# A change to a kernel

A Trainium2 kernel in raw Bass. Each change is traced through the code before it is run; then its result is given, and at the end why.

## The inputs

From the reference program:

~~~python
kernel_name = 'mk_gnn_resnorm_d1_gnn_r32_957e03'
_drawn_inputs = setup_inputs
def setup_inputs(seed: int=0):
    np.random.seed(seed)
    _w = jnp.asarray
    def _rec_inputs():
        import jax
        import jax.numpy as jnp
        _gk = jax.random.key(seed)
        x = -0.000202 + 1 * jax.random.normal(jax.random.fold_in(_gk, 1), (50000, 128), jnp.float32)
        src = jax.random.randint(jax.random.fold_in(_gk, 2), (50000,), 0, 50000, jnp.int32)
        dst = jnp.minimum((50000 * jax.random.uniform(jax.random.fold_in(_gk, 3), (50000,)) ** 2.0).astype(jnp.int32), 49999)
        _o = jnp.argsort(dst, stable=True)
        src = src[_o]
        dst = dst[_o]
        edge_weight = jax.random.uniform(jax.random.fold_in(_gk, 12), (50000,), jnp.float32, 0.0, 0.999998)
        return (x, src, dst, edge_weight)
    x, src, dst, edge_weight = _rec_inputs()
    def _L0_gnn_setup():
        import jax, jax.numpy as jnp
        import numpy as np
        N, E, H = (50000, 25000, 128)
        LN_EPS = 1e-05
        def layer_norm(x, gamma, beta):
            mu = jnp.mean(x, axis=-1, keepdims=True)
            var = jnp.mean((x - mu) ** 2, axis=-1, keepdims=True)
            return (x - mu) * jax.lax.rsqrt(var + LN_EPS) * gamma + beta
        key = jax.random.key(seed)
        ks = jax.random.split(key, 8)
        sc = 1.0 / np.sqrt(2 * H)
        return {'x': jax.random.normal(ks[0], (N, H), dtype=jnp.float32), 'edge_index': jax.random.randint(ks[1], (2, E), 0, N, dtype=jnp.int64), 'edge_weights': jax.random.uniform(ks[2], (E,), dtype=jnp.float32), 'msg_w': jax.random.normal(ks[3], (2 * H, H), dtype=jnp.float32) * sc, 'msg_b': jnp.zeros((H,), jnp.float32), 'msg_g': jnp.ones((H,), jnp.float32), 'msg_beta': jnp.zeros((H,), jnp.float32), 'upd_w': jax.random.normal(ks[4], (2 * H, H), dtype=jnp.float32) * sc, 'upd_b': jnp.zeros((H,), jnp.float32), 'upd_g': jnp.ones((H,), jnp.float32), 'upd_beta': jnp.zeros((H,), jnp.float32), 'gate_w': jax.random.normal(ks[5], (H, 1), dtype=jnp.float32) / np.sqrt(H), 'gate_b': jnp.zeros((1,), jnp.float32)}
    _L0_gnn_all = _L0_gnn_setup()
    _L0_gnn_in = {k: v for k, v in _L0_gnn_all.items() if k in ('msg_w', 'msg_b', 'msg_g', 'msg_beta', 'upd_w', 'upd_b', 'upd_g', 'upd_beta', 'gate_w', 'gate_b')}
    del _L0_gnn_all
    return {'x': x, 'src': src, 'dst': dst, 'edge_weight': edge_weight, 'L0_gnn_msg_w': _L0_gnn_in['msg_w'], 'L0_gnn_msg_b': _L0_gnn_in['msg_b'], 'L0_gnn_msg_g': _L0_gnn_in['msg_g'], 'L0_gnn_msg_beta': _L0_gnn_in['msg_beta'], 'L0_gnn_upd_w': _L0_gnn_in['upd_w'], 'L0_gnn_upd_b': _L0_gnn_in['upd_b'], 'L0_gnn_upd_g': _L0_gnn_in['upd_g'], 'L0_gnn_upd_beta': _L0_gnn_in['upd_beta'], 'L0_gnn_gate_w': _L0_gnn_in['gate_w'], 'L0_gnn_gate_b': _L0_gnn_in['gate_b']}
def setup_inputs(seed=0):
    import zlib
    import numpy as np
    out = dict(_drawn_inputs(seed))
    spreads = {'L0_gnn_msg_b': (0.0, 0.8),
     'L0_gnn_msg_g': (1.0, 0.6),
     'L0_gnn_msg_beta': (0.0, 0.8),
     'L0_gnn_upd_b': (0.0, 0.1),
     'L0_gnn_upd_g': (1.0, 0.2),
     'L0_gnn_upd_beta': (0.0, 0.297)}
    factors = {}
    for name, (base, spread) in spreads.items():
        noise = np.random.default_rng([zlib.crc32(name.encode()), seed]).standard_normal(out[name].shape)
        drawn = base * np.exp(spread * noise) if base else spread * noise
        out[name] = jnp.asarray(drawn.astype(out[name].dtype))
    for name, factor in factors.items():
        out[name] = (out[name] * factor).astype(out[name].dtype)
    return out
~~~

## The kernel

This version passes the check below. Parts that the changes do not touch are left out, as marked.

~~~python
import numpy as np
import concourse.bass as bass
from concourse import mybir
from contextlib import ExitStack
P = 128
F32 = mybir.dt.float32
BF16 = mybir.dt.bfloat16
I32 = mybir.dt.int32
ALU = mybir.AluOpType
ACT = mybir.ActivationFunctionType
AX = mybir.AxisListType
EPS = 1e-5
COUNT_EPS = 1e-8
def build(nc, x, src, dst, edge_w, msg_w, msg_b, msg_g, msg_beta, upd_w, upd_b, upd_g, upd_beta, gate_w, gate_b, out):
    N, H = x.shape
    E = src.shape[0]
    assert H == P
    BODY = 8
    PAIRS = BODY // 2
    BODIES = -(-E // (P * BODY))
    TILES = BODIES * BODY
    BE = P * BODY
    REST = E - (BODIES - 1) * BE
    LAG = 7
    ROW = H + 1
    SPACE = P * TILES
    TROWS = SPACE + BE
    assert SPACE >= N + P and 0 < REST <= BE and BE == 1024
    LATER = 1.0 / 1024
    ZC = 16
    ZROWS = TROWS // (P * ZC)
    assert ZROWS * P * ZC == TROWS
    GT = 8
    GN = GT * P
    GROUPS = -(-N // GN)
    assert GROUPS == BODIES
    UT = 2
    UNITS = PAIRS * GROUPS
    DELAY = 2 * PAIRS
    PEELED = 5
    XRING = 8
    DEPTH = 9
    table = nc.dram_tensor("table", [TROWS, ROW], F32).ap()
    ctx = ExitStack()
    with ctx:
        def sb(name, shape, dt=F32):
            return ctx.enter_context(nc.sbuf_tensor(name, shape, dt))
        def sem(name):
            return ctx.enter_context(nc.semaphore(name))
        ident = sb("ident", [P, P])
        order = sb("order", [P, P])
        ones3 = sb("ones3", [3, P], BF16)
        zeros = sb("zeros", [P, ZROWS * ROW])
        eps_c = sb("eps_c", [P, 1])
# ... lines 55 to 61 left out
        gate_w_b = sb("gate_w_b", [P, H])
# ... lines 63 to 93 left out
        xT = sb("xT", [P, 2, 4 * P])
        same = sb("same", [P, 4, P])
        dup = sb("dup", [P, BODY])
        pick = sb("pick", [P, BODY])
        scat_i = sb("scat_i", [P, BODY], I32)
        sumsq = sb("sumsq", [P, BODY])
        std = sb("std", [P, BODY])
        rstd = sb("rstd", [P, BODY])
        junk = sb("junk", [P, 2, P])
        z = sb("z", [P, 4, P])
        em = sb("em", [P, 4, P])
        stage = sb("stage", [P, BODY, ROW])
        x_early = sb("x_early", [P, 2, GT, H])
        dot_junk = sb("dot_junk", [P, GT, H])
        dots = sb("dots", [P, 2, GT])
        gates = sb("gates", [P, GROUPS * GT])
        xg = sb("xg", [P, XRING, UT, H])
        tg = sb("tg", [P, XRING, UT, ROW])
        cnt = sb("cnt", [P, 4, 3, UT])
        mg = sb("mg", [P, 4, UT, H])
        nT = sb("nT", [P, 2, 2 * UT, P])
        hg = sb("hg", [P, 4, UT, H])
        yg = sb("yg", [P, 4, UT, H])
        og = sb("og", [P, 4, UT, H])
        nsq = sb("nsq", [P, UT, H])
# ... lines 119 to 127 left out
        psum = ctx.enter_context(nc.psum_tensor("psum", [P, 8, 512], F32))
# ... lines 129 to 150 left out
        rstd_made = sem("rstd_made")
        z_made = sem("z_made")
        em_made = sem("em_made")
        summed = sem("summed")
        staged = sem("staged")
        scattered = sem("scattered")
        zeroed = [sem(f"zeroed{i}") for i in range(2)]
        raw_f = sem("raw_f")
        turned = sem("turned")
        tabled = sem("tabled")
        redo_ready = sem("redo_ready")
        redo_summed = sem("redo_summed")
        early_loaded = [sem(f"early_loaded{i}") for i in range(2)]
        padded = sem("padded")
        dots_made = sem("dots_made")
        gates_made = sem("gates_made")
        unit_loaded = [sem(f"unit_loaded{i}") for i in range(XRING)]
        cnt_step = sem("cnt_step")
        scale_ready = sem("scale_ready")
        mean_made = sem("mean_made")
        n_transposed = sem("n_transposed")
        n_xT = sem("n_xT")
        n_y = sem("n_y")
        n_squared = sem("n_squared")
        n_std = sem("n_std")
# ... lines 176 to 179 left out
        n_sum = sem("n_sum")
# ... lines 181 to 187 left out
        def await_next(eng, sem, count, due, by):
            if isinstance(count, int):
                eng.wait_ge(sem, count)
            else:
                eng.wait_ge(sem, due)
                eng.reg_add(due, due, by)
        def bodies(eng, body, turn=None):
            for i in range(PEELED):
                body(i, i % 2)
            with eng.Fori(0, (BODIES - PEELED) // 2) as h:
                body(2 * h + PEELED, 1)
                body(2 * h + (PEELED + 1), 0)
        def tail(turn):
            for j in range(PAIRS * BODIES - DELAY, UNITS + DEPTH):
                turn(j, j % XRING)
        def once_more(eng, unit, prepare=None, finish=None):
            eng.wait_ge(redo_ready, 4)
            flag = eng.value_load(redo[0:1, 0:1])
            with eng.If(flag > 0):
                if prepare:
                    prepare()
                with eng.Fori(0, GROUPS // 2) as h:
                    for a in range(2):
                        for k in range(PAIRS):
                            s = (PAIRS * (GROUPS + a) + k) % XRING
                            unit(2 * PAIRS * h + (UNITS + PAIRS * a + k), s, 2 * h + a)
                for k in range(PAIRS):
                    unit(2 * UNITS - PAIRS + k, (2 * UNITS - PAIRS + k) % XRING, GROUPS - 1)
                if finish:
                    finish()
        def there(n):
            return not isinstance(n, int) or 0 <= n < UNITS
        def reused(n, ring):
            return not isinstance(n, int) or n >= ring
        def filled_to(n, slot, ring, by):
            return by // ring * (n - slot) + by
        def unit_rows(a, base, kk):
            return a[bass.ds(base, GN), :].rearrange("(p c h) n -> p c (h n)", c=PAIRS, h=UT)[:, kk, :]
        @block.sync
        def _(sp):
            zview = table.rearrange("(p c r) n -> p c (r n)", c=ZC, r=ZROWS)
            def zero(c):
                if c >= 2:
                    sp.wait_ge(zeroed[c % 2], 16 * (c // 2))
                sp.dma_start(zview[:, c, :], zeros[:, :]).then_inc(zeroed[c % 2], 16)
            sp.wait_ge(filled, 1)
            zero(0)
            sp.wait_ge(padded, 2)
            for t, a in ((src_raw, src), (dst_raw, dst)):
                sp.dma_start(t[0:BODIES - 1, :], a[0:E - REST].rearrange("(b e) -> b e", e=BE)).then_inc(loaded_idx, 16)
                sp.dma_start(t[BODIES - 1:BODIES, 0:REST], a[E - REST:E].rearrange("(b e) -> b e", b=1)).then_inc(loaded_idx, 16)
            sp.wait_ge(padded, 3)
            sp.dma_start(raw3[0:BODIES - 1, 2, :], edge_w[0:E - REST].rearrange("(b e) -> b e", e=BE)).then_inc(loaded_idx, 16)
            sp.dma_start(raw3[BODIES - 1:BODIES, 2, 0:REST], edge_w[E - REST:E].rearrange("(b e) -> b e", b=1)).then_inc(loaded_idx, 16)
            def base_of(m):
                if isinstance(m, int):
                    return max(N - GN * (m + 1), 0)
                return sp.snap(m * -GN + (N - GN))
            def load_early(m, a, base):
                if not isinstance(m, int) or m >= 2:
                    sp.wait_ge(dots_made, GT * (m - 1))
                sp.dma_start(x_early[:, a, :, :].rearrange("p t n -> p (t n)"),
                             x[bass.ds(base, GN), :].rearrange("(p t) n -> p (t n)", t=GT)).then_inc(early_loaded[a], 16)
            def load(n, q, table_base, base, scattered_to=None):
                if reused(n, XRING):
                    used = n - 7 if isinstance(n, int) else sp.snap(n - 7)
                if q % PAIRS == 0 and scattered_to is not None:
                    sp.wait_ge(scattered, scattered_to)
                if reused(n, XRING):
                    sp.wait_ge(n_sum, used)
                sp.dma_start(tg[:, q, :, :].rearrange("p t n -> p (t n)"), unit_rows(table, table_base, q % PAIRS)).then_inc(unit_loaded[q], 16)
                sp.dma_start(xg[:, q, :, :].rearrange("p t n -> p (t n)"), unit_rows(x, base, q % PAIRS)).then_inc(unit_loaded[q], 16)
            def last_stores(n):
                for c in range(n - 4, n):
                    sp.wait_ge(stored[c % 4], filled_to(c, c % 4, 4, 16))
            def store(n, q, last, base):
                sp.wait_ge(o_done, n + 1)
                if last and q % PAIRS == 0:
                    last_stores(n)
                sp.dma_start(unit_rows(out, base, q % PAIRS),
                             og[:, q % 4, :, :].rearrange("p t n -> p (t n)")).then_inc(stored[q % 4], 16)
            def turn(j, q, i, bases):
                if there(j):
                    if q % PAIRS == 0 and not (isinstance(j, int) and j in (0, UNITS - PAIRS)):
                        sp.reg_sub(table_row, table_row, table_step)
                    last = isinstance(j, int) and j >= UNITS - PAIRS
                    load(j, q, table_last if last else sp.snap(table_row), bases[0], 16 * BODY * (i - 1))
                if there(j - 9):
                    back = 5 if q % PAIRS == 0 else 4
                    store(j - 9, (q - 9) % XRING, isinstance(i, int) and i - back == GROUPS - 1, bases[back - 3])
            load_early(0, 0, base_of(0))
            for c in range(1, ZC):
                zero(c)
            load_early(1, 1, base_of(1))
            sp.wait_ge(redo_ready, 4)
            table_row = sp.alloc_register("table_row")
            sp.reg_mov(table_row, sp.value_load(redo[0:1, 1:2], min_val=0, max_val=SPACE))
            table_step = sp.value_load(redo[0:1, 2:3], min_val=0, max_val=GN)
            table_last = sp.value_load(redo[0:1, 3:4], min_val=0, max_val=SPACE)
            def body(i, a):
                bases = base_of(i - 2), base_of(i - 4), base_of(i - 5), base_of(i + 1)
                for k in range(PAIRS):
                    turn(PAIRS * i + (k - DELAY), (PAIRS * a + k) % XRING, i, bases)
                    if k == 0 and (not isinstance(i, int) or 1 <= i < GROUPS - 1):
                        load_early(i + 1, 1 - a, bases[3])
            for i in range(PEELED):
                body(i, i % 2)
            with sp.Fori(0, (BODIES - PEELED) // 2 - 1) as h:
                body(2 * h + PEELED, 1)
                body(2 * h + (PEELED + 1), 0)
            for i in range(BODIES - 2, BODIES):
                body(i, i % 2)
            tail(lambda j, q: turn(j, q, j // PAIRS + 2, (base_of(j // PAIRS), base_of(j // PAIRS - 2), base_of(j // PAIRS - 3))))
            last_stores(UNITS)
            def unit(n, q, m):
                if q % PAIRS == 0:
                    again[0] = base_of(m)
                load(n, q, again[0], again[0])
                store(n, q, isinstance(m, int), again[0])
            again = [None]
            once_more(sp, unit, finish=lambda: last_stores(2 * UNITS))
        @block.gpsimd
        def _(pool):
            slot_used = pool.alloc_register("slot_used")
            before = pool.alloc_register("before")
            pool.reg_mov(slot_used, BODY * PEELED - BODY + 1)
            pool.reg_mov(before, 16 * (BODY * PEELED - LAG))
            nc.gpsimd.memset(src_raw[:, :], 0).then_inc(padded, 1)
            nc.gpsimd.memset(dst_raw[:, :], N + P - 1).then_inc(padded, 1)
            nc.gpsimd.memset(raw3[:, 2, :], 0.0).then_inc(padded, 1)
            nc.gpsimd.memset(reverse[:, :], 0.0).then_inc(consts, 1)
            nc.gpsimd.memset(ident[:, :], 0.0).then_inc(consts, 1)
            nc.gpsimd.memset(order[:, :], 1.0).then_inc(consts, 1)
            pool.wait_ge(consts, 3)
            nc.gpsimd.affine_select(out=reverse[:, :], in_=reverse[:, :], compare_op=ALU.not_equal, fill=1.0,
                                    base=1 - BODIES, pattern=[[1, BODIES]], channel_multiplier=1).then_inc(consts, 1)
            nc.gpsimd.affine_select(out=ident[:, :], in_=ident[:, :], compare_op=ALU.not_equal, fill=1.0,
                                    base=0, pattern=[[-1, P]], channel_multiplier=1).then_inc(consts, 1)
            nc.gpsimd.affine_select(out=order[:, :], in_=order[:, :], compare_op=ALU.is_ge, fill=LATER,
                                    base=0, pattern=[[1, P]], channel_multiplier=-1).then_inc(consts, 1)
            nc.gpsimd.iota(spare_row[:, :], pattern=[[0, 1]], base=N, channel_multiplier=1,
                           allow_small_or_imprecise_dtypes=True).then_inc(consts, 1)
            nc.gpsimd.iota(bound_t[:, :].rearrange("p (m u) -> p m u", u=BODY), pattern=[[-GN, BODIES], [0, BODY]],
                           base=N, channel_multiplier=0, allow_small_or_imprecise_dtypes=True).then_inc(consts, 1)
            def gather(i, u):
                first = isinstance(i, int) and i == 0
                if u % 4 == 0:
                    pool.wait_ge(idx_staged, 2 * i + (u // 4 + 1))
                if not first:
                    await_next(pool, transposed, BODY * i + (u - BODY + 1), slot_used, 1)
                for j, idx in ((0, src_i), (1, dst_i)):
                    nc.gpsimd.indirect_dma_start(
                        rows[:, u, j, :], None, x, bass.IndirectOffsetOnAxis(ap=idx[:, u:u + 1], axis=0)
                    ).then_inc(gathered[u], 16)
            def scatter(i, u):
                pool.wait_ge(staged, PAIRS * i + (u // 2 + 1))
                pool.wait_ge(scat_ready, 2 * (PAIRS * i + (u // 2 + 1)))
                if isinstance(i, int) and i == 0 and u == 0:
                    for z in zeroed:
                        pool.wait_ge(z, 16 * ZC // 2)
                else:
                    await_next(pool, scattered, 16 * (BODY * i + u), before, 16)
                nc.gpsimd.indirect_dma_start(
                    table, bass.IndirectOffsetOnAxis(ap=scat_i[:, u:u + 1], axis=0), stage[:, u, :], None,
                    compute_op=ALU.add).then_inc(scattered, 16)
            def body(i, a):
                for u in range(BODY):
                    if u >= LAG:
                        scatter(i, u - LAG)
                    elif not isinstance(i, int) or i > 0:
                        scatter(i - 1, u - LAG + BODY)
                    gather(i, u)
            bodies(pool, body)
            for u in range(BODY - LAG, BODY):
                scatter(BODIES - 1, u)
        @block.tensor
        def _(pe):
# ... lines 365 to 379 left out
            def transposes(i, k, a):
# ... lines 381 to 391 left out
                for h in range(2):
                    u = 2 * k + h
                    pe.wait_ge(gathered[u], 32 * i + 32)
                    for j in range(2):
                        last = nc.tensor.transpose(XTb[:, (2 * h + j) * P:(2 * h + j + 1) * P], rows[:, u, j, :], ident[:, :])
                    last.then_inc(transposed, 1)
            def products(i, k):
                s = PAIRS * i + k
                b = k % 2
                pe.wait_ge(xT_ready, s + 1)
                if not (isinstance(s, int) and s == 0):
                    pe.wait_ge(z_made, 2 * s)
                for h in range(2):
                    o = Yb[:, h * 2 * H:(h + 1) * 2 * H]
                    nc.tensor.matmul(o, ones3[:, :], bias3_m[:, :], start=True, stop=False)
                    nc.tensor.matmul(o, xT[:, b, 2 * h * P:(2 * h + 1) * P], msg_wg[:, 0, :], start=False, stop=False)
                    last = nc.tensor.matmul(o, xT[:, b, (2 * h + 1) * P:(2 * h + 2) * P], msg_wg[:, 1, :], start=False, stop=True)
                last.then_inc(y_ready, 1)
            def sums(s, b):
                pe.wait_ge(em_made, 2 * s + 2)
                if not isinstance(s, int) or s >= 1:
                    pe.wait_ge(staged, s)
                for h in range(2):
                    q = 2 * b + h
                    last = nc.tensor.matmul(Ab[:, h * P:(h + 1) * P], same[:, q, :], em[:, q, :], start=True, stop=True)
                last.then_inc(summed, 1)
            def unit_transposes(n, q):
                pe.wait_ge(unit_loaded[q], filled_to(n, q, XRING, 32))
                pe.wait_ge(mean_made, n + 1)
                if reused(n, 2):
                    pe.wait_ge(n_xT, n - 1)
                for t in range(UT):
                    nc.tensor.transpose(XTn[q % 2][:, 2 * t * P:(2 * t + 1) * P], xg[:, q, t, :], ident[:, :])
                    last = nc.tensor.transpose(XTn[q % 2][:, (2 * t + 1) * P:(2 * t + 2) * P], mg[:, q % 4, t, :], ident[:, :])
                last.then_inc(n_transposed, 1)
            def unit_products(n, q):
                pe.wait_ge(n_xT, n + 1)
                if reused(n, 2):
                    pe.wait_ge(n_z, n - 1)
                for t in range(UT):
                    o = Yn[q % 2][:, t * 2 * H:(t + 1) * 2 * H]
                    nc.tensor.matmul(o, ones3[:, :], bias3_u[:, :], start=True, stop=False)
                    nc.tensor.matmul(o, nT[:, q % 2, 2 * t, :], upd_wg[:, 0, :], start=False, stop=False)
                    last = nc.tensor.matmul(o, nT[:, q % 2, 2 * t + 1, :], upd_wg[:, 1, :], start=False, stop=True)
                last.then_inc(n_y, 1)
            def body(i, a):
                for k in range(PAIRS):
                    n = PAIRS * i + (k - DELAY - 3)
                    q = (PAIRS * a + k - 3) % XRING
                    transposes(i, k, a)
                    if there(n):
                        unit_transposes(n, q)
                    if not (isinstance(i, int) and i == 0 and k == 0):
                        sums(PAIRS * i + (k - 1), (k - 1) % 2)
                    products(i, k)
                    if there(n):
                        unit_products(n, q)
            bodies(pe, body)
            sums(PAIRS * BODIES - 1, 1)
            def unit(n, q, m=None):
                unit_transposes(n, q)
                unit_products(n, q)
            def turn(j, q):
                if there(j - 3):
                    unit(j - 3, (q - 3) % XRING)
            tail(turn)
            once_more(pe, unit)
        @block.scalar
        def _(act):
            act.dma_start(msg_raw[:, :, :], msg_w.rearrange("(a p) n -> p a n", p=P)).then_inc(loaded_w, 16)
            act.dma_start(upd_raw[:, :, :], upd_w.rearrange("(a p) n -> p a n", p=P)).then_inc(loaded_w, 16)
            act.dma_start(gate_w_b[:, :], gate_w.rearrange("n a -> a n").broadcast_to([P, H])).then_inc(loaded_w, 16)
            for j, (g, b) in enumerate(((msg_g, msg_beta), (upd_g, upd_beta))):
                act.dma_start(gains[:, j, :], g.rearrange("(a n) -> a n", a=1).broadcast_to([P, H])).then_inc(loaded_w, 16)
                act.dma_start(betas[:, j, :], b.rearrange("(a n) -> a n", a=1).broadcast_to([P, H])).then_inc(loaded_w, 16)
            act.dma_start(bias_raw[:, 0, :], msg_b.rearrange("(a n) -> a n", a=1)).then_inc(loaded_w, 16)
            act.dma_start(bias_raw[:, 1, :], upd_b.rearrange("(a n) -> a n", a=1)).then_inc(loaded_w, 16)
            act.dma_start(gate_b_b[:, :], gate_b.rearrange("(a n) -> a n", a=1).broadcast_to([P, 1])).then_inc(loaded_w, 16)
# ... lines 470 to 474 left out
            def evacuate(i, k):
                s = PAIRS * i + k
                act.wait_ge(transposed, 2 * s + 2)
                if not isinstance(s, int) or s >= 2:
                    act.wait_ge(y_ready, s - 1)
                nc.scalar.activation(xT[:, k % 2, :], XTb[:, :], ACT.Copy).then_inc(xT_ready, 1)
            def variances(i, k):
                s = PAIRS * i + k
                act.wait_ge(y_ready, s + 1)
                if not isinstance(s, int) or s >= 1:
                    act.wait_ge(squared, 2 * s)
                for h in range(2):
                    u = 2 * k + h
                    nc.scalar.activation(junk[:, h, :], Yb[:, h * 2 * H:h * 2 * H + H], ACT.Square,
                                         accum_out=sumsq[:, u:u + 1]).then_inc(squared, 1)
                act.wait_ge(squared, 2 * s + 2)
                nc.scalar.activation(std[:, 2 * k:2 * k + 2], sumsq[:, 2 * k:2 * k + 2], ACT.Sqrt, bias=eps_c[:, :],
                                     scale=1.0 / H).then_inc(std_ready, 1)
            def sums(s, k):
                act.wait_ge(summed, s + 1)
                if not isinstance(s, int) or s >= PAIRS:
                    act.wait_ge(scattered, 32 * s + 16 * (2 - BODY))
                nc.scalar.activation(stage[:, 2 * k:2 * k + 2, 0:H], Ab[:, 0:2 * P].rearrange("p (h n) -> p h n", h=2),
                                     ACT.Copy).then_inc(staged, 1)
            def make_gates(m, a):
                act.wait_ge(dots_made, GT * m + GT)
                nc.scalar.activation(gates[:, bass.ds(GT * m, GT)], dots[:, a, :], ACT.Sigmoid,
                                     bias=gate_b_b[:, :]).then_inc(gates_made, 1)
            def evacuate_unit(n, q):
                act.wait_ge(n_transposed, n + 1)
                if reused(n, 2):
                    act.wait_ge(n_y, n - 1)
                nc.scalar.activation(nT[:, q % 2, :, :].rearrange("p t n -> p (t n)"), XTn[q % 2][:, :], ACT.Copy).then_inc(n_xT, 1)
            def variances_unit(n, q):
                act.wait_ge(n_y, n + 1)
                if reused(n, 4):
                    act.wait_ge(n_std, n - 3)
                if reused(n, 1):
                    act.wait_ge(n_squared, UT * n)
                for t in range(UT):
                    nc.scalar.activation(nsq[:, t, :], Yn[q % 2][:, 2 * t * H:2 * t * H + H], ACT.Square,
                                         accum_out=ss_u[:, q % 4, t:t + 1]).then_inc(n_squared, 1)
                act.wait_ge(n_squared, UT * n + UT)
                if reused(n, 4):
                    act.wait_ge(n_rstd, n - 3)
                nc.scalar.activation(std_u[:, q % 4, :], ss_u[:, q % 4, :], ACT.Sqrt, scale=1.0 / H, bias=eps_c[:, :]).then_inc(n_std, 1)
            def gated(n, q, m):
                act.wait_ge(n_z, n + 1)
                act.wait_ge(n_gate, 2 * m + 2)
                for t in range(UT):
                    c = UT * (q % PAIRS) + t
                    last = nc.scalar.activation(hg[:, q % 4, t, :], hg[:, q % 4, t, :], ACT.Relu,
                                                scale=gate[:, q // PAIRS, c:c + 1])
                last.then_inc(n_h, 1)
            def std_out(n, q):
                act.wait_ge(n_mv, n + 1)
                if reused(n, 4):
                    act.wait_ge(o_rstd, n - 3)
                nc.scalar.activation(std_o[:, q % 4, :], mv[:, q % 4, :, 1], ACT.Sqrt, bias=eps_c[:, :]).then_inc(o_std, 1)
            def body(i, a):
                for k in range(PAIRS):
                    j = PAIRS * i + (k - DELAY)
                    q = PAIRS * a + k
                    evacuate(i, k)
                    if there(j - 5):
                        gated(j - 5, (q - 5) % XRING, i - 4 if k == 0 else i - 3)
                    if k == 1 and not (isinstance(i, int) and i == 0):
                        make_gates(i - 1, 1 - a)
                    if there(j - 3):
                        evacuate_unit(j - 3, (q - 3) % XRING)
                    if not (isinstance(i, int) and i == 0 and k == 0):
                        sums(PAIRS * i + (k - 1), (k - 1) % PAIRS)
                    variances(i, k)
                    if there(j - 7):
                        std_out(j - 7, (q - 7) % XRING)
                    if there(j - 3):
                        variances_unit(j - 3, (q - 3) % XRING)
            bodies(act, body)
            sums(PAIRS * BODIES - 1, PAIRS - 1)
            make_gates(GROUPS - 1, (GROUPS - 1) % 2)
            def turn(j, q):
                if there(j - 5):
                    gated(j - 5, (q - 5) % XRING, (j - 5) // PAIRS)
                if there(j - 7):
                    std_out(j - 7, (q - 7) % XRING)
                if there(j - 3):
                    evacuate_unit(j - 3, (q - 3) % XRING)
                    variances_unit(j - 3, (q - 3) % XRING)
            tail(turn)
            def unit(n, q, m):
                evacuate_unit(n, q)
                variances_unit(n, q)
                gated(n, q, m + GROUPS)
                std_out(n, q)
            once_more(act, unit)
        @block.vector
        def _(dve):
            stats_made = dve.alloc_register("stats_made")
            dve.reg_mov(stats_made, PAIRS * PEELED - DELAY - 6 + 1)
            done = [0]
            step = setup_step
            def link(ins):
                done[0] += 1
                ins.then_inc(step, 1)
                dve.wait_ge(step, done[0])
            nc.vector.memset(zeros[:, :], 0.0).then_inc(filled, 1)
            link(nc.vector.memset(ones3[:, :], 1.0))
# ... lines 582 to 587 left out
            def tiles_in_order(b):
                return b[:, 0:TILES].rearrange("p (u m) -> p m u", u=BODY)
            def whole(t):
                return t[:, 0:TILES].rearrange("p (m u) -> p m u", u=BODY)
# ... lines 592 to 600 left out
            def stage_idx(i, h):
                lo = BODY * i + 4 * h
                nc.vector.tensor_copy(src_i[:, 4 * h:4 * h + 4], src_t[:, bass.ds(lo, 4)])
                nc.vector.tensor_copy(dst_i[:, 4 * h:4 * h + 4], dgat_t[:, bass.ds(lo, 4)]).then_inc(idx_staged, 1)
            stage_idx(0, 0)
            stage_idx(0, 1)
# ... lines 607 to 639 left out
            def scale(n, q, step):
                if step == 0:
                    dve.wait_ge(unit_loaded[q], filled_to(n, q, XRING, 32))
                    if reused(n, 4):
                        dve.wait_ge(mean_made, n - 3)
                    nc.vector.tensor_scalar(cnt[:, q % 4, 0, :], tg[:, q, :, H], COUNT_EPS, None, ALU.add).then_inc(cnt_step, 1)
                elif step == 1:
                    dve.wait_ge(cnt_step, 2 * n + 1)
                    nc.vector.reciprocal(cnt[:, q % 4, 1, :], cnt[:, q % 4, 0, :]).then_inc(cnt_step, 1)
                else:
                    dve.wait_ge(cnt_step, 2 * n + 2)
                    nc.vector.scalar_tensor_tensor(cnt[:, q % 4, 2, :], tg[:, q, :, H], 0.0, cnt[:, q % 4, 1, :],
                                                   ALU.is_gt, ALU.mult).then_inc(scale_ready, 1)
            def mean(n, q):
                dve.wait_ge(scale_ready, n + 1)
                if reused(n, 4):
                    dve.wait_ge(n_transposed, n - 3)
                for t in range(UT):
                    last = nc.vector.tensor_scalar(mg[:, q % 4, t, :], tg[:, q, t, 0:H], cnt[:, q % 4, 2, t:t + 1], None, ALU.mult)
                last.then_inc(mean_made, 1)
            def group_gates(m, a, again):
                if again or not isinstance(m, int) or m >= 2:
                    dve.wait_ge(n_sum, PAIRS * (m - 1) + (UNITS if again else 0))
                if not again:
                    dve.wait_ge(gates_made, m + 1)
                these = gates[:, bass.ds(GT * m, GT)]
                nc.vector.tensor_copy(gate[:, a, :], these).then_inc(n_gate, 1)
                nc.vector.tensor_scalar(keep[:, a, :], these, -1.0, 2.0, ALU.mult, ALU.add).then_inc(n_gate, 1)
            def root_update(n, q):
                dve.wait_ge(n_std, n + 1)
                if reused(n, 4):
                    dve.wait_ge(n_z, n - 3)
                nc.vector.reciprocal(rstd_u[:, q % 4, :], std_u[:, q % 4, :]).then_inc(n_rstd, 1)
            def norm_update(n, q):
                dve.wait_ge(n_rstd, n + 1)
                if reused(n, 4):
                    dve.wait_ge(n_sum, n - 3)
                for t in range(UT):
                    last = nc.vector.scalar_tensor_tensor(
                        hg[:, q % 4, t, :], Yn[q % 2][:, (2 * t + 1) * H:(2 * t + 2) * H], rstd_u[:, q % 4, t:t + 1],
                        betas[:, 1, :], ALU.mult, ALU.add)
                last.then_inc(n_z, 1)
            def residual(n, q, m):
                dve.wait_ge(n_h, n + 1)
                dve.wait_ge(n_gate, 2 * m + 2)
                if reused(n, 4):
                    dve.wait_ge(o_done, n - 3)
                for t in range(UT):
                    c = UT * (q % PAIRS) + t
                    last = nc.vector.scalar_tensor_tensor(
                        yg[:, q % 4, t, :], xg[:, q, t, :], keep[:, q // PAIRS, c:c + 1], hg[:, q % 4, t, :], ALU.mult, ALU.add)
                last.then_inc(n_sum, 1)
            def moments(n, q):
                if reused(n, 2):
                    dve.wait_ge(n_mv, n - 1)
                dve.wait_ge(n_sum, n + 1)
                for t in range(UT):
                    last = nc.vector.bn_stats(stats[:, q % 2, t, :], yg[:, q % 4, t, :])
                last.then_inc(n_stats, 1)
            def aggregate(n, q):
                if reused(n, 4):
                    dve.wait_ge(o_done, n - 3)
                await_next(dve, n_stats, n + 1, stats_made, 1)
                for t in range(UT):
                    last = nc.vector.bn_aggr(mv[:, q % 4, t, :], stats[:, q % 2, t, :])
                last.then_inc(n_mv, 1)
            def root_out(n, q):
                dve.wait_ge(o_std, n + 1)
                if reused(n, 4):
                    dve.wait_ge(o_done, n - 3)
                nc.vector.reciprocal(rstd_o[:, q % 4, :], std_o[:, q % 4, :]).then_inc(o_rstd, 1)
            def norm_out(n, q):
                dve.wait_ge(o_rstd, n + 1)
                if reused(n, 4):
                    dve.wait_ge(stored[q % 4], filled_to(n - 4, q % 4, 4, 16))
                for t in range(UT):
                    last = nc.vector.tensor_scalar(og[:, q % 4, t, :], yg[:, q % 4, t, :], mv[:, q % 4, t, 0:1],
                                                   rstd_o[:, q % 4, t:t + 1], ALU.subtract, ALU.mult)
                last.then_inc(o_done, 1)
            def gate_dots(m, a, k):
                if k == 0:
                    dve.wait_ge(early_loaded[a], filled_to(m, a, 2, 16))
                    if not isinstance(m, int) or m >= 2:
                        dve.wait_ge(gates_made, m - 1)
                    if not isinstance(m, int) or m >= 1:
                        dve.wait_ge(dots_made, GT * m)
                for t in (2 * k, 2 * k + 1):
                    nc.vector.scalar_tensor_tensor(dot_junk[:, t, :], x_early[:, a, t, :], 1.0, gate_w_b[:, :], ALU.mult, ALU.mult,
                                                   accum_out=dots[:, a, t:t + 1]).then_inc(dots_made, 1)
            def stage_keys(i, a):
                if not isinstance(i, int) or i >= 2:
                    dve.wait_ge(em_made, BODY * (i - 1))
                    dve.wait_ge(scat_ready, BODY * (i - 1))
                lo = BODY * i
                nc.vector.tensor_copy(above_s[:, a, :], above_t[:, bass.ds(lo, BODY)])
                nc.vector.tensor_copy(w_s[:, a, :], w_t[:, bass.ds(lo, BODY)])
                nc.vector.tensor_copy(key_s[:, a, :], key_t[:, bass.ds(lo, BODY)]).then_inc(key_staged, 1)
            stage_keys(0, 0)
            def body(i, a):
                for k in range(PAIRS):
# ... lines 740 to 751 left out
                    for h in range(2):
                        u = 2 * k + h
                        nc.vector.scalar_tensor_tensor(
                            same[:, 2 * b + h, :], Db[:, h * P:(h + 1) * P], key_s[:, a, u:u + 1], order[:, :],
                            ALU.is_equal, ALU.mult, accum_out=dup[:, u:u + 1]).then_inc(same_made, 1)
                    if k % 2 == 1:
                        stage_idx(i + 1, k // 2)
# ... lines 759 to 766 left out
                    dve.wait_ge(same_made, 2 * s + 2)
                    nc.vector.scalar_tensor_tensor(pick[:, pr], dup[:, pr], 2.0, above_s[:, a, pr], ALU.is_lt, ALU.mult).then_inc(picked, 1)
                    if there(j - 6):
                        moments(j - 6, (q - 6) % XRING)
# ... lines 771 to 775 left out
                    nc.vector.tensor_scalar(scat_i[:, pr], pick[:, pr], spare_row[:, :], None, ALU.add).then_inc(scat_ready, 1)
                    nc.vector.tensor_scalar(stage[:, pr, H], dup[:, pr], 1 / LATER, 1 - 1 / LATER, ALU.mult, ALU.add).then_inc(scat_ready, 1)
                    if there(j - 6):
                        aggregate(j - 6, (q - 6) % XRING)
# ... lines 780 to 790 left out
                    for h in range(2):
                        u = 2 * k + h
                        nc.vector.scalar_tensor_tensor(
                            z[:, 2 * b + h, :], Yb[:, h * 2 * H + H:(h + 1) * 2 * H], rstd[:, u:u + 1], betas[:, 0, :],
                            ALU.mult, ALU.add).then_inc(z_made, 1)
                    for h in range(2):
                        u = 2 * k + h
                        dve.wait_ge(z_made, 2 * s + (h + 1))
                        nc.vector.tensor_scalar(em[:, 2 * b + h, :], z[:, 2 * b + h, :], 0.0, w_s[:, a, u:u + 1],
                                                ALU.max, ALU.mult).then_inc(em_made, 1)
                    if there(j - 8):
                        norm_out(j - 8, (q - 8) % XRING)
                    gate_dots(i, a, k)
            bodies(dve, body)
            def turn(j, q):
                if j % PAIRS == 0 and j // PAIRS - 1 < GROUPS:
                    group_gates(j // PAIRS - 1, (j // PAIRS - 1) % 2, False)
                if there(j - 4):
                    root_update(j - 4, (q - 4) % XRING)
                    norm_update(j - 4, (q - 4) % XRING)
                if there(j - 6):
                    residual(j - 6, (q - 6) % XRING, (j - 6) // PAIRS)
                    moments(j - 6, (q - 6) % XRING)
                    aggregate(j - 6, (q - 6) % XRING)
                if there(j - 1):
                    for step in range(3):
                        scale(j - 1, (q - 1) % XRING, step)
                    mean(j - 1, (q - 1) % XRING)
                if there(j - 8):
                    root_out(j - 8, (q - 8) % XRING)
                    norm_out(j - 8, (q - 8) % XRING)
            tail(turn)
            def unit(n, q, m):
                for step in range(3):
                    scale(n, q, step)
                mean(n, q)
                if q % PAIRS == 0:
                    group_gates(m, q // PAIRS, True)
                root_update(n, q)
                norm_update(n, q)
                residual(n, q, m + GROUPS)
                moments(n, q)
                aggregate(n, q)
                root_out(n, q)
                norm_out(n, q)
            once_more(dve, unit, prepare=lambda: dve.reg_mov(stats_made, UNITS + 1))
_INS = ["x", "src", "dst", "edge_weight", "L0_gnn_msg_w", "L0_gnn_msg_b", "L0_gnn_msg_g", "L0_gnn_msg_beta",
        "L0_gnn_upd_w", "L0_gnn_upd_b", "L0_gnn_upd_g", "L0_gnn_upd_beta", "L0_gnn_gate_w", "L0_gnn_gate_b"]
def kernel(**inputs):
# ... lines 840 to 845 left out
    for name in _INS:
        a = _np.ascontiguousarray(inputs[name])
        arrays[f"in_{name}_dram"] = a
        args.append(nc.dram_tensor(f"in_{name}_dram", a.shape, _mybir.dt.from_np(a.dtype), kind="ExternalInput").ap())
    args.append(nc.dram_tensor("out_0_dram", inputs["x"].shape, _mybir.dt.float32, kind="ExternalOutput").ap())
# ... lines 851 to 854 left out
~~~

## The check

Each version is built for the chip and then run in the instruction-level simulator with its race detector on. The run must end, and the outputs must be finite and agree with the reference within bounds. A version can fail by a data race, a semaphore race, a deadlock, NaN or inf, wrong values, a read of memory that it has not written, or a refusal by the build. The simulator fills memory that was never written with NaN and refuses most reads of bytes that still belong to an earlier tile.

## Change 1, to the kernel above

~~~diff
--- before.py
+++ after.py
@@ -39,6 +39,7 @@
     DELAY = 2 * PAIRS
     PEELED = 5
     XRING = 8
+    PAUSE = 4
     DEPTH = 9
     table = nc.dram_tensor("table", [TROWS, ROW], F32).ap()
     ctx = ExitStack()
@@ -103,7 +104,7 @@
         z = sb("z", [P, 4, P])
         em = sb("em", [P, 4, P])
         stage = sb("stage", [P, BODY, ROW])
-        x_early = sb("x_early", [P, 2, GT, H])
+        x_early = sb("x_early", [P, PAIRS, UT, H])
         dot_junk = sb("dot_junk", [P, GT, H])
         dots = sb("dots", [P, 2, GT])
         gates = sb("gates", [P, GROUPS * GT])
@@ -160,7 +161,7 @@
         tabled = sem("tabled")
         redo_ready = sem("redo_ready")
         redo_summed = sem("redo_summed")
-        early_loaded = [sem(f"early_loaded{i}") for i in range(2)]
+        early_loaded = [sem(f"early_loaded{i}") for i in range(PAIRS)]
         padded = sem("padded")
         dots_made = sem("dots_made")
         gates_made = sem("gates_made")
@@ -197,9 +198,13 @@
             with eng.Fori(0, (BODIES - PEELED) // 2) as h:
                 body(2 * h + PEELED, 1)
                 body(2 * h + (PEELED + 1), 0)
-        def tail(turn):
+        def tail(stages):
             for j in range(PAIRS * BODIES - DELAY, UNITS + DEPTH):
-                turn(j, j % XRING)
+                for step, behind, behind_last in stages:
+                    if j - behind < UNITS - PAIRS:
+                        step(j - behind, (j - behind) % XRING)
+                    if UNITS - PAIRS <= j - PAUSE - behind_last < UNITS:
+                        step(j - PAUSE - behind_last, (j - PAUSE - behind_last) % XRING)
         def once_more(eng, unit, prepare=None, finish=None):
             eng.wait_ge(redo_ready, 4)
             flag = eng.value_load(redo[0:1, 0:1])
@@ -243,11 +248,10 @@
                 if isinstance(m, int):
                     return max(N - GN * (m + 1), 0)
                 return sp.snap(m * -GN + (N - GN))
-            def load_early(m, a, base):
-                if not isinstance(m, int) or m >= 2:
-                    sp.wait_ge(dots_made, GT * (m - 1))
-                sp.dma_start(x_early[:, a, :, :].rearrange("p t n -> p (t n)"),
-                             x[bass.ds(base, GN), :].rearrange("(p t) n -> p (t n)", t=GT)).then_inc(early_loaded[a], 16)
+            def load_early(n, k, base):
+                if not isinstance(n, int) or n >= PAIRS:
+                    sp.wait_ge(dots_made, UT * (n - 3))
+                sp.dma_start(x_early[:, k, :, :].rearrange("p t n -> p (t n)"), unit_rows(x, base, k)).then_inc(early_loaded[k], 16)
             def load(n, q, table_base, base, scattered_to=None):
                 if reused(n, XRING):
                     used = n - 7 if isinstance(n, int) else sp.snap(n - 7)
@@ -266,30 +270,24 @@
                     last_stores(n)
                 sp.dma_start(unit_rows(out, base, q % PAIRS),
                              og[:, q % 4, :, :].rearrange("p t n -> p (t n)")).then_inc(stored[q % 4], 16)
-            def turn(j, q, i, bases):
-                if there(j):
-                    if q % PAIRS == 0 and not (isinstance(j, int) and j in (0, UNITS - PAIRS)):
-                        sp.reg_sub(table_row, table_row, table_step)
-                    last = isinstance(j, int) and j >= UNITS - PAIRS
-                    load(j, q, table_last if last else sp.snap(table_row), bases[0], 16 * BODY * (i - 1))
-                if there(j - 9):
-                    back = 5 if q % PAIRS == 0 else 4
-                    store(j - 9, (q - 9) % XRING, isinstance(i, int) and i - back == GROUPS - 1, bases[back - 3])
-            load_early(0, 0, base_of(0))
-            for c in range(1, ZC):
-                zero(c)
-            load_early(1, 1, base_of(1))
             sp.wait_ge(redo_ready, 4)
             table_row = sp.alloc_register("table_row")
             sp.reg_mov(table_row, sp.value_load(redo[0:1, 1:2], min_val=0, max_val=SPACE))
             table_step = sp.value_load(redo[0:1, 2:3], min_val=0, max_val=GN)
             table_last = sp.value_load(redo[0:1, 3:4], min_val=0, max_val=SPACE)
             def body(i, a):
-                bases = base_of(i - 2), base_of(i - 4), base_of(i - 5), base_of(i + 1)
+                bases = [base_of(i), base_of(i + 1), base_of(i - 2), base_of(i - 4), base_of(i - 5)]
                 for k in range(PAIRS):
-                    turn(PAIRS * i + (k - DELAY), (PAIRS * a + k) % XRING, i, bases)
-                    if k == 0 and (not isinstance(i, int) or 1 <= i < GROUPS - 1):
-                        load_early(i + 1, 1 - a, bases[3])
+                    s = PAIRS * i + k
+                    q = PAIRS * a + k
+                    if not isinstance(s, int) or 2 <= s < UNITS - 2:
+                        load_early(s + 2, (k + 2) % PAIRS, bases[(k + 2) // PAIRS])
+                    if there(s - DELAY):
+                        if k == 0 and not (isinstance(i, int) and i == 2):
+                            sp.reg_sub(table_row, table_row, table_step)
+                        load(s - DELAY, q, sp.snap(table_row), bases[2], 16 * BODY * (i - 1))
+                    if there(s - DELAY - 9):
+                        store(s - DELAY - 9, (q - 9) % XRING, False, bases[4 if k == 0 else 3])
             for i in range(PEELED):
                 body(i, i % 2)
             with sp.Fori(0, (BODIES - PEELED) // 2 - 1) as h:
@@ -297,7 +295,13 @@
                 body(2 * h + (PEELED + 1), 0)
             for i in range(BODIES - 2, BODIES):
                 body(i, i % 2)
-            tail(lambda j, q: turn(j, q, j // PAIRS + 2, (base_of(j // PAIRS), base_of(j // PAIRS - 2), base_of(j // PAIRS - 3))))
+            def load_step(n, q):
+                if n == UNITS - 2 * PAIRS:
+                    sp.reg_sub(table_row, table_row, table_step)
+                load(n, q, table_last if n >= UNITS - PAIRS else sp.snap(table_row), base_of(n // PAIRS), 16 * BODY * (n // PAIRS + 1))
+            def store_step(n, q):
+                store(n, q, n >= UNITS - PAIRS, base_of(n // PAIRS))
+            tail([(load_step, 0, 0), (store_step, 9, 4)])
             last_stores(UNITS)
             def unit(n, q, m):
                 if q % PAIRS == 0:
@@ -451,10 +455,7 @@
             def unit(n, q, m=None):
                 unit_transposes(n, q)
                 unit_products(n, q)
-            def turn(j, q):
-                if there(j - 3):
-                    unit(j - 3, (q - 3) % XRING)
-            tail(turn)
+            tail([(unit, 3, 0)])
             once_more(pe, unit)
         @block.scalar
         def _(act):
@@ -552,15 +553,10 @@
             bodies(act, body)
             sums(PAIRS * BODIES - 1, PAIRS - 1)
             make_gates(GROUPS - 1, (GROUPS - 1) % 2)
-            def turn(j, q):
-                if there(j - 5):
-                    gated(j - 5, (q - 5) % XRING, (j - 5) // PAIRS)
-                if there(j - 7):
-                    std_out(j - 7, (q - 7) % XRING)
-                if there(j - 3):
-                    evacuate_unit(j - 3, (q - 3) % XRING)
-                    variances_unit(j - 3, (q - 3) % XRING)
-            tail(turn)
+            def transformed(n, q):
+                evacuate_unit(n, q)
+                variances_unit(n, q)
+            tail([(lambda n, q: gated(n, q, n // PAIRS), 5, 1), (std_out, 7, 2), (transformed, 3, 0)])
             def unit(n, q, m):
                 evacuate_unit(n, q)
                 variances_unit(n, q)
@@ -717,14 +713,14 @@
                                                    rstd_o[:, q % 4, t:t + 1], ALU.subtract, ALU.mult)
                 last.then_inc(o_done, 1)
             def gate_dots(m, a, k):
+                dve.wait_ge(early_loaded[k], 16 * m + 16)
                 if k == 0:
-                    dve.wait_ge(early_loaded[a], filled_to(m, a, 2, 16))
                     if not isinstance(m, int) or m >= 2:
                         dve.wait_ge(gates_made, m - 1)
                     if not isinstance(m, int) or m >= 1:
                         dve.wait_ge(dots_made, GT * m)
                 for t in (2 * k, 2 * k + 1):
-                    nc.vector.scalar_tensor_tensor(dot_junk[:, t, :], x_early[:, a, t, :], 1.0, gate_w_b[:, :], ALU.mult, ALU.mult,
+                    nc.vector.scalar_tensor_tensor(dot_junk[:, t, :], x_early[:, k, t - 2 * k, :], 1.0, gate_w_b[:, :], ALU.mult, ALU.mult,
                                                    accum_out=dots[:, a, t:t + 1]).then_inc(dots_made, 1)
             def stage_keys(i, a):
                 if not isinstance(i, int) or i >= 2:
@@ -802,24 +798,24 @@
                         norm_out(j - 8, (q - 8) % XRING)
                     gate_dots(i, a, k)
             bodies(dve, body)
-            def turn(j, q):
-                if j % PAIRS == 0 and j // PAIRS - 1 < GROUPS:
-                    group_gates(j // PAIRS - 1, (j // PAIRS - 1) % 2, False)
-                if there(j - 4):
-                    root_update(j - 4, (q - 4) % XRING)
-                    norm_update(j - 4, (q - 4) % XRING)
-                if there(j - 6):
-                    residual(j - 6, (q - 6) % XRING, (j - 6) // PAIRS)
-                    moments(j - 6, (q - 6) % XRING)
-                    aggregate(j - 6, (q - 6) % XRING)
-                if there(j - 1):
-                    for step in range(3):
-                        scale(j - 1, (q - 1) % XRING, step)
-                    mean(j - 1, (q - 1) % XRING)
-                if there(j - 8):
-                    root_out(j - 8, (q - 8) % XRING)
-                    norm_out(j - 8, (q - 8) % XRING)
-            tail(turn)
+            def means(n, q):
+                for step in range(3):
+                    scale(n, q, step)
+                mean(n, q)
+            def update(n, q):
+                if q % PAIRS == 0:
+                    group_gates(n // PAIRS, q // PAIRS, False)
+                root_update(n, q)
+                norm_update(n, q)
+            def summed_up(n, q):
+                residual(n, q, n // PAIRS)
+                moments(n, q)
+                aggregate(n, q)
+            def finished(n, q):
+                root_out(n, q)
+                norm_out(n, q)
+            group_gates(GROUPS - 3, (GROUPS - 3) % 2, False)
+            tail([(update, 4, 1), (summed_up, 6, 2), (means, 1, 0), (finished, 8, 3)])
             def unit(n, q, m):
                 for step in range(3):
                     scale(n, q, step)
~~~

### Trace

1. The hunks, in order.
 - `PAUSE = 4` is added.
 - `x_early` goes from `[P, 2, GT, H]` to `[P, PAIRS, UT, H]`: 2·8·128 = 2048 floats per partition become 4·2·128 = 1024.
 - `early_loaded` grows from 2 to 4 semaphores.
 - `tail` now takes a list of stages `(step, behind, behind_last)`.
 - `load_early` becomes per unit `(n, k, base)` on slot `k`, waiting on `dots_made`.
 - The sync engine's `turn`, the two initial `load_early` calls and the loop `for c in range(1, ZC): zero(c)` are removed. The body does the early load, table load and store itself.
 - The sync tail becomes `load_step` and `store_step`.
 - The TensorE and ScalarE tails use stages.
 - `gate_dots` waits on `early_loaded[k]` and reads slot `k`.
 - The VectorE tail uses stages, preceded by `group_gates(GROUPS - 3, ...)`.

2. Constants. E = N = 50000 and BE = 1024, so BODIES = 49, GROUPS = 49, UNITS = 196, PAIRS = 4, DELAY = 8. TILES = 392, SPACE = 50176, TROWS = 51200, ZROWS = 25. SBUF use shrinks by 4096 bytes per partition, so space is no concern.

3. New views. `unit_rows(x, base, k)` gives `[P, 256]` for 128 partitions of 8 rows, two rows per unit. `x_early[:, k, :, :]` flattened is also `[P, 256]`. Old partition p held rows 8p..8p+7 with t = 2k + h; the new one holds rows 8p+2k+h in slot k at h = `t - 2 * k`, which is 0 or 1. The rows and dots columns agree. Shapes close.

4. Which early loads are issued? The body says `if not isinstance(s, int) or 2 <= s < UNITS - 2: load_early(s + 2, (k + 2) % PAIRS, ...)`.
 - i = 0, k = 2 gives s = 2 and n = 4 into slot 0.
 - s = 3 gives n = 5 into slot 1.
 - i = 1, k = 0 gives s = 4 and n = 6 into slot 2 (k + 2 = 2, bases[0]).
 - The middle trip i = 20, k = 3 gives s = 83 and n = 85 into slot 1 with bases[1], which is group 21. That fits 85 // 4 = 21.
 - The last is s = 193, n = 195, slot 3.
 So n = 4..195 are covered. Who loads n = 0..3? Formerly `load_early(0, 0, base_of(0))` and `load_early(1, 1, base_of(1))` filled the first two groups. Both are deleted, and no added line calls `load_early` for n below 4. The sync block is printed whole, and no other diff line touches it.

5. First use of slot 0. VectorE at i = 0, k = 0 runs `gate_dots(0, 0, 0)`, which begins with `dve.wait_ge(early_loaded[k], 16 * m + 16)`, that is `early_loaded[0] >= 16`. The only increments of `early_loaded[0]` are the DMAs for n = 0 mod 4, and the first issued is n = 4. That DMA sits behind `if not isinstance(n, int) or n >= PAIRS: sp.wait_ge(dots_made, UT * (n - 3))`, which is `dots_made >= 2`. `dots_made` is incremented only in `gate_dots`, after the wait above; it is still 0. VectorE waits for sync and sync waits for VectorE. This is a closed cycle with no dependence on timing.

6. Could the sync engine escape by issuing slot 0 earlier? At s = 0 and 1 the early branch is false. `there(s - DELAY)` is `there(-8)` and `there(-7)`, false, and the store test is false. So sync's first action after the redo values is the wait for `dots_made >= 2`. If `redo_ready` never reached 4, sync would stop sooner, which is also a hang. No path leaves the cycle.

7. The removed zeroing. `zero(c)` sends chunk c of the table to zero and increments `zeroed[c % 2]`. Before, c = 0..15 gave 8 DMAs per semaphore, 128 each. Now only `zero(0)` remains, so `zeroed[0]` reaches 16 and `zeroed[1]` stays 0. The GpSimd `scatter(0, 0)` does `for z in zeroed: pool.wait_ge(z, 16 * ZC // 2)`, which is 128 on both. That can never be met. `scatter(0, 0)` is called in body i = 0 at u = 7, so GpSimd blocks there. `sums` on ScalarE would then stall at s = 4 on `scattered`. This is a second, independent hang, again certain.

8. Tail indices. j runs from 188 to 204. Non-last units: `store_step` 179..191, then last units 192..195 at j = 200..203. `finished` last units fall at j = 199..202. All 196 units are reached on each engine.

9. Gates in the VectorE tail. `group_gates(GROUPS - 3, ...)` handles group 46. Then `update` at j = 188 has n = 184, q = 0, and so calls `group_gates(46, 0, False)` again. Would `n_gate` still count right? Each call adds 2, so from there `n_gate` runs 2 ahead and `gated` for group 47 could pass `n_gate >= 96` before group 47's gate is copied. Body lines around `group_gates` are partly left out, but the old tail also began at group 46 with j = 188, so the repeat is real. This would be an ordering fault near the end, never reached.

10. Build. The new waits and DMAs use the same engines and kinds of operand; `load_early` targets SBUF from DRAM on the sync queue. Sync snaps five bases per body against four before, and nothing printed limits that. No refusal shows in these lines.

11. Weighing. The cycle of step 5 is met in the first VectorE body, before any output, on every schedule; the unmet wait of step 7 also holds GpSimd. The extra gate group of step 9 lies 46 groups later. No read of unwritten `x_early` bytes happens first, because the wait precedes it. The forecast is a deadlock.

Verdict before the run: it deadlocks (chance of passing: 2 in 100).

### Result

The version deadlocked.

~~~text
DeadlockException: Deadlock detected!
simulate(): machine quiescent with 21 timeline(s) still parked — deadlock:
  core 0 I-1078: parked on SemWait { wait: SyncWait { sync_type: semaphore, id: 132, ant_name: Some("zeroed0"), wait_mode: sem_ge_imm, wait_value: Some(128), wait_reg: None }, receive_overhead_ns: 8 }
  core 0 I-1940: parked on SemWait { wait: SyncWait { sync_type: semaphore, id: 123, ant_name: Some("same_made"), wait_mode: sem_ge_imm, wait_value: Some(4), wait_reg: None }, receive_overhead_ns: 29 }
  core 0 I-3321: parked on SemWait { wait: SyncWait { sync_type: semaphore, id: 118, ant_name: Some("transposed"), wait_mode: sem_ge_imm, wait_value: Some(6), wait_reg: None }, receive_overhead_ns: 4 }
  core 0 I-4803: parked on SemWait { wait: SyncWait { sync_type: semaphore, id: 139, ant_name: Some("early_loaded0"), wait_mode: sem_ge_imm, wait_value: Some(16), wait_reg: None }, receive_overhead_ns: 7 }
[cut]
~~~

## Trying a fix

Steps 5 and 7 found both cycles: the message parks `early_loaded0` at 16 and `zeroed0` at 128, and its remainder is cut. The repair issues units 0 to 3 and chunks 1 to 15 before the `redo_ready` wait. Step 9's repeated `group_gates` call goes too.

~~~diff
--- before.py
+++ after.py
@@ -271,4 +271,8 @@
                 sp.dma_start(unit_rows(out, base, q % PAIRS),
                              og[:, q % 4, :, :].rearrange("p t n -> p (t n)")).then_inc(stored[q % 4], 16)
+            for k in range(PAIRS):
+                load_early(k, k, base_of(0))
+            for c in range(1, ZC):
+                zero(c)
             sp.wait_ge(redo_ready, 4)
             table_row = sp.alloc_register("table_row")
@@ -815,5 +819,4 @@
                 root_out(n, q)
                 norm_out(n, q)
-            group_gates(GROUPS - 3, (GROUPS - 3) % 2, False)
             tail([(update, 4, 1), (summed_up, 6, 2), (means, 1, 0), (finished, 8, 3)])
             def unit(n, q, m):
~~~

Each `early_loaded` semaphore then gets 49 increments of 16, and each `zeroed` semaphore reaches 128. Unit 4 waits for `dots_made >= 2`, which unit 0 now supplies. `update` alone makes groups 46 to 48, so `n_gate` ends at 98. The risk is that unit 4 follows `redo_ready`, whose producer is left out but likely in the setup, and that the reordered tail has never run. Its waits and rings close on recount, so a pass is likely. Chance of passing: 86 in 100.

The patched version passed the check.

The pass confirms that the two groups of start-up calls, with the repeated gate call gone, let the run end with right values; it was not run on a chip. The patch cures both hangs and keeps the staged tail and per-unit prefetch. "Both cycles" is loose: step 7 is a shortage of increments, not a cycle. `n_gate` ends at 98 only if `once_more` adds no second pass. No run tested the gate hunk alone, and placing the producer of `redo_ready` in the setup was a guess at left-out lines.

## Why change 1 failed

The deciding rule comes from the code: a wait needs enough increments that can be issued without first passing that wait. Before the change, two early loads and the `zero(c)` loop, all issued ahead of the body, supplied them. On a chip the waits would hang too; the Trainium skill's page on debugging hangs lists unsatisfiable semaphore waits as a cause.

The trace in hindsight. The forecast was right. Steps 5 and 7 decided it, and the message shows both waits. One consequence in step 7 is false: `sums` on ScalarE would not be reached at s = 4. GpSimd blocks in `scatter(0, 0)` before it issues `gather(0, 7)`, so the transposes of s = 3 wait for `gathered[7]`, and from that fault alone ScalarE would already stop in `evacuate(0, 3)`, which needs `transposed` at 8. Step 9's counts hold: 46 groups give 92, and group 46 counted twice gives 96. It left out that `gated` also waits on `n_z` at `n + 1`, raised by `norm_update` after group 47's copies are issued. The early use of the gate that it claimed was therefore never shown: that wait rules it out. Steps 6 and 9 touch left-out lines: the increments of `redo_ready` and the body's gate calls.

To carry over. When a change rewrites a ring's prefetch or deletes start-up calls, count for each wait on the semaphores concerned the increments that can still come without passing that wait, and check that the first slots are still loaded by something that does not wait on their own consumer.
